# A change to a kernel

A Trainium2 kernel in raw Bass. Each change is traced through the code before it is run; then its result is given, and at the end why.

## The inputs

From the reference program:

~~~python
kernel_name = 'mk_conv_attn_hybrid_d2_conv_nhwc256_r2_bd814d'
~~~

The reference program's inputs, by name, type and shape:

~~~text
x: float32 [4, 32, 32, 128]
L0_conv_Wq: float32 [128, 128]
L0_conv_Wk: float32 [128, 128]
L0_conv_Wv: float32 [128, 128]
L0_conv_w_lr: float32 [128]
L0_conv_w_forget: float32 [128]
L0_conv_w_eta: float32 [128]
L0_conv_w1_0: float32 [128, 256]
L0_conv_w2_0: float32 [256, 128]
L0_conv_w1_1: float32 [128, 256]
L0_conv_w2_1: float32 [256, 128]
L1_attn_Wt: float32 [128, 32]
L1_attn_Wx: float32 [128, 32]
L1_attn_bh: float32 [32]
L1_attn_Wa: float32 [32, 1]
L1_attn_ba: float32 [1]
L1_ffn_Wr: float32 [128, 8]
L1_ffn_br: float32 [8]
L1_ffn_ln_g: float32 [8, 128]
L1_ffn_ln_b: float32 [8, 128]
L1_ffn_W1: float32 [8, 128, 512]
L1_ffn_b1: float32 [8, 512]
L1_ffn_W2: float32 [8, 512, 128]
L1_ffn_b2: float32 [8, 128]
~~~

## The kernel

This version passes the check below. Parts that the changes do not touch are left out, as marked.

~~~python
from contextlib import ExitStack
import concourse.bass as bass
from concourse import mybir
F32 = mybir.dt.float32
BF16 = mybir.dt.bfloat16
ALU = mybir.AluOpType
ACT = mybir.ActivationFunctionType
AX = mybir.AxisListType
B, T, C, D = 4, 32, 32, 128
S = T * C
NT = B * S // 128
DE = 256
# ... lines 13 to 15 left out
E = 8
H = 512
# ... lines 18 to 20 left out
C_ID, C_MEAN, C_GRP, C_BAND, C_EDGE, C_RANK, C_SEL = 0, 128, 256, 384, 544, 800, 808
C_ALL = C_SEL + 512
PARAMS = ("21", "11", "10", "20")
def prepare(nc, st, sb, inp, consts):
    sem = lambda name: st.enter_context(nc.semaphore(name))
# ... lines 26 to 28 left out
    with ExitStack() as ctx:
# ... lines 30 to 35 left out
        mv = ctx.enter_context(nc.sbuf_tensor("mv", [128, B, 2], F32))
# ... lines 37 to 46 left out
        load_x, load_c, load_w, load_p = sem("load_x"), sem("load_c"), sem("load_w"), sem("load_p")
# ... lines 48 to 56 left out
        with nc.Block() as block:
            @block.sync
            def _(sp):
# ... lines 60 to 63 left out
                sp.dma_start(sb["x1"][:, :, :], inp["x"].rearrange("b t c d -> (b t c) d").rearrange("(n p) d -> p n d", p=128)).then_inc(sb["load_xb"], 16)
            @block.scalar
            def _(act):
                for a, k in ((0, "L0_conv_Wq"), (128, "L0_conv_Wk"), (256, "L0_conv_Wv")):
                    act.dma_start(wcat[:, a:a + 128], inp[k]).then_inc(load_w, 16)
                for i, k in enumerate(("L0_conv_w_lr", "L0_conv_w_forget", "L0_conv_w_eta")):
                    act.dma_start(wcat[:, 384 + i:385 + i], inp[k].rearrange("(d a) -> d a", a=1)).then_inc(load_w, 16)
# ... lines 71 to 75 left out
                for g in range(T // 4):
                    act.wait_ge(xt_done, g + 1)
                    nc.scalar.copy(xf[:, 4 * g:4 * g + 4, :, :].rearrange("p t b c -> p (t b c)"), ps[g % 4][:, :]).then_inc(xf_ready, 1)
# ... lines 79 to 83 left out
                def k_turned(g):
                    act.wait_ge(qk_turned, 2 * g + 2)
                    nc.scalar.copy(sb["kf"][:, 4 * g:4 * g + 4, :].rearrange("p t n -> p (t n)"), ps[6 + g % 2][:, :]).then_inc(qk_ready, 1)
                for t in range(T):
                    act.wait_ge(proj_done, t + 1)
                    nc.scalar.copy(proj[:, t, :], ps[t % 4][:, 0:NP]).then_inc(proj_ready, 1)
# ... lines 90 to 103 left out
            def _(pe):
                cst = sb["cst"]
                ident = cst[:, C_ID:C_ID + 128]
                pe.wait_ge(load_c, 16)
                pe.wait_ge(load_x, 64)
                for t in range(T):
                    if t % 4 == 0 and t >= 16:
                        pe.wait_ge(xf_ready, t // 4 - 3)
                    i = nc.tensor.transpose(ps[(t // 4) % 4][:, 128 * (t % 4):128 * (t % 4) + 128], xs[:, t, :], ident)
# ... lines 113 to 119 left out
                pe.wait_ge(load_w, 16 * 6)
# ... lines 121 to 131 left out
                for g in range(T // 4):
# ... lines 133 to 135 left out
                    for j in range(2):
                        if g >= 2:
                            pe.wait_ge(q_copied, g - 1)
                        for i in range(4):
                            t = 4 * g + i
                            src = proj[:, t, 0:128] if j == 0 else sb["ktok"][:, t, :]
                            m = nc.tensor.transpose(ps[4 + 2 * j + g % 2][:, 128 * i:128 * i + 128], src, ident)
# ... lines 143 to 148 left out
            def _(dve):
# ... lines 150 to 157 left out
                for b in range(B):
                    i = nc.vector.bn_aggr(mv[:, b, :], bst[:, b, :, :].rearrange("p h s -> p (h s)"))
                i.then_inc(gn_chain, 1)
                dve.wait_ge(gn_chain, 2)
                nc.vector.tensor_copy(me[:, :, 0], mv[:, :, 0])
                for b in range(B):
                    i = nc.vector.scalar_tensor_tensor(out=me[:, b, 1:2], in0=mv[:, b, 0:1], scalar=mv[:, b, 0:1],
                                                       in1=mv[:, b, 1:2], op0=ALU.mult, op1=ALU.add)
# ... lines 166 to 173 left out
                nc.vector.scalar_tensor_tensor(out=gvar[:, :], in0=gvar[:, :], scalar=1e-5, in1=ge[:, :, 1],
                                               op0=ALU.add, op1=ALU.add).then_inc(gn_chain, 1)
# ... lines 176 to 181 left out
                for b in range(B):
                    nc.vector.tensor_scalar(xg[:, :, b, :], xf[:, :, b, :], grs[:, b:b + 1], gneg[:, b:b + 1],
                                            ALU.mult, ALU.add).then_inc(xg_ready, 1)
                for c in range(NCK):
                    st_ = slice(CH * c, CH * c + CH)
                    dve.wait_ge(sq_ready, c + 1)
                    nc.vector.tensor_reduce(ss[:, st_, :], squares(c).rearrange("p t (j f) -> p t j f", j=2), AX.X, ALU.add).then_inc(nrm_chain, 1)
# ... lines 189 to 197 left out
                for b in range(B):
                    nc.vector.tensor_copy(sb["coef"][:, :, b], gates[:, b, 1, :])
                    nc.vector.tensor_scalar(sb["coef"][:, :, 4 + b], gates[:, b, 0, :], -1.0, 1.0, ALU.mult, ALU.add)
# ... lines 201 to 207 left out
def learn(nc, st, sb):
    sem = lambda name: st.enter_context(nc.semaphore(name))
    with ExitStack() as ctx:
        def buf(name, shape):
            return ctx.enter_context(nc.sbuf_tensor("l_" + name, shape, F32))
# ... lines 213 to 226 left out
        def bank(name, n=1):
            return ctx.enter_context(nc.psum_tensor("lp_" + name, [128, 512 * n], F32))
# ... lines 229 to 235 left out
        wt_done, wt_ready = sem("l_wt"), sem("l_wt_ready")
# ... lines 237 to 259 left out
        def rotated(engine, forward, backward):
            forward(-1, grads=False)
            with engine.Fori(0, T - 1) as t:
# ... lines 263 to 266 left out
        with nc.Block() as block:
            @block.gpsimd
            def _(pool):
# ... lines 270 to 274 left out
                def ahead(t, k, i):
                    pool.wait_ge(em_ready, t * 3 + i)
                    pool.wait_ge(q_ready, t * 3 + i)
                    nc.gpsimd.tensor_tensor(P[k][:, :, :], P[k][:, :, :], eM[k][:, :, :], ALU.add).then_inc(p_ready, 1)
                def forward(p, grads=True, steps=True):
                    if grads:
                        ahead(p, "11", 3)
                        pool.wait_ge(q21_ready, p + 1)
                        for h in range(2):
                            pool.wait_ge(mom_ready, p * 8 + 8 + G21 + h + 1)
                            nc.gpsimd.tensor_tensor(W["21"][:, half(h), :], Q21[:, half(h), :], M["21"][:, half(h), :], ALU.add).then_inc(w_ready["21"], 1)
# ... lines 286 to 303 left out
            def _(act):
# ... lines 305 to 316 left out
                def feature(t, n, dst, width):
                    act.wait_ge(turned, t * 6 + n)
                    nc.scalar.copy(dst[:, :], ps_t[:, 0:width]).then_inc(gf_ready, 1)
                def wt(t, n, k, h):
                    act.wait_ge(wt_done, t * 6 + n + h + 1)
                    nc.scalar.copy(flat(WT[k][:, half(h), :]), wt_bank(k, h)).then_inc(wt_ready, 1)
                def masked(dst, src, ready):
                    for b in range(B):
                        i = nc.scalar.copy(dst[rows(b), b, :], src[rows(b), :])
# ... lines 326 to 332 left out
                def forward(p, grads=True, steps=True):
# ... lines 334 to 340 left out
                    nc.scalar.copy(cf[:, :], step_of(t, "coef")).then_inc(cf_in, 1)
# ... lines 342 to 352 left out
                def backward(t):
# ... lines 354 to 368 left out
                    for b in range(B):
                        i = nc.scalar.copy(km[rows(b), b, :], sb["ktok"][rows(b), bass.ds(t, 1), :].rearrange("p a n -> p (a n)"))
# ... lines 371 to 373 left out
                    nc.scalar.copy(g0c[:, :], g[0][:, :]).then_inc(g0c_ready, 1)
# ... lines 375 to 378 left out
                for k, p in (("20", ps_a), ("21", ps_t)):
                    for b in range(B):
                        i = nc.scalar.copy(W[k][:, b, :], p[:, 0:256])
# ... lines 382 to 386 left out
            def _(dve):
                def momentum(t, k, n, b):
                    dve.wait_ge(grad_done, t * 8 + n + b // 2 + 1)
                    i = nc.vector.scalar_tensor_tensor(out=M[k][:, b, :], in0=M[k][:, b, :], scalar=cf[:, b:b + 1],
                                                       in1=grad_bank(n, b // 2)[:, 256 * (b % 2):256 * (b % 2) + 256],
                                                       op0=ALU.mult, op1=ALU.add)
                    if b % 2:
                        i.then_inc(mom_ready, 1)
                def update(t, k, n, i, h):
                    dve.wait_ge(p_ready, t * 3 + i)
                    dve.wait_ge(grad_done, t * 8 + n + h + 1)
                    nc.vector.tensor_tensor(flat(W[k][:, half(h), :]), flat(P[k][:, half(h), :]), grad_bank(n, h), ALU.add).then_inc(w_ready[k], 1)
                def momentum_after(t, k, n, h):
                    nc.vector.tensor_tensor(flat(M[k][:, half(h), :]), flat(eM[k][:, half(h), :]), grad_bank(n, h), ALU.add).then_inc(mom_ready, 1)
                def slope_in(t, l):
                    dve.wait_ge(pre_ready, t * 4 + 2 * l + 2)
                    nc.vector.scalar_tensor_tensor(out=u[l][:, :], in0=aq[l][:, :], scalar=1.0, in1=ca[l][:, :],
                                                   op0=ALU.add, op1=ALU.mult).then_inc(u_ready[l], 1)
                    nc.vector.scalar_tensor_tensor(out=dd[l][:, :], in0=aq[l][:, :], scalar=1.0 / 3.0, in1=ca[l][:, :],
                                                   op0=ALU.add, op1=ALU.mult).then_inc(u_ready[l], 1)
                def slope_out(t, l):
                    dve.wait_ge(tanh_ready[l], t * 2 + 2)
                    dve.wait_ge(u_ready[l], t * 2 + 2)
                    nc.vector.scalar_tensor_tensor(out=dd[l][:, :], in0=tq[l][:, :], scalar=-1.0, in1=dd[l][:, :],
                                                   op0=ALU.add, op1=ALU.mult).then_inc(slope_ready[l], 1)
                    dve.wait_ge(slope_ready[l], t * 2 + 1)
                    nc.vector.scalar_tensor_tensor(out=gp[l][:, :], in0=th[l][:, :], scalar=0.5, in1=dd[l][:, :],
                                                   op0=ALU.mult, op1=ALU.add).then_inc(slope_ready[l], 1)
                def slope_times(t, l, p, n):
                    dve.wait_ge(slope_ready[l], t * 2 + 2)
                    dve.wait_ge(mm_done, t * 7 + n)
                    nc.vector.scalar_tensor_tensor(out=da[l][:, :], in0=gp[l][:, :], scalar=0.5, in1=p[:, 0:256],
                                                   op0=ALU.add, op1=ALU.mult).then_inc(chain, 1)
                def forward(p, grads=True, steps=True):
# ... lines 421 to 431 left out
                    if steps:
                        dve.wait_ge(mm_done, t * 7 + H1)
                        nc.vector.tensor_tensor(h1[:, :], ps_h[:, 0:128], step_of(t, "ktok"), ALU.add).then_inc(chain, 1)
                    if grads:
                        update(p, "11", G11, 3, 1)
                    if steps:
                        dve.wait_ge(chain, t * 6 + K_H1)
                        dve.wait_ge(cf_in, t + 1)
                        nc.vector.scalar_tensor_tensor(out=hv[:, :], in0=h1[:, :], scalar=cf[:, 8:9], in1=step_of(t, "vs"),
                                                       op0=ALU.mult, op1=ALU.subtract).then_inc(chain, 1)
# ... lines 442 to 449 left out
                def backward(t):
# ... lines 451 to 453 left out
                    nc.vector.scalar_tensor_tensor(out=dp[:, :], in0=ps_h[:, 0:128], scalar=cf[:, 8:9], in1=hv[:, :],
                                                   op0=ALU.mult, op1=ALU.add).then_inc(chain, 1)
# ... lines 456 to 459 left out
                    nc.vector.tensor_tensor(dh1[:, :], ps_h[:, 0:128], dp[:, :], ALU.add).then_inc(chain, 1)
# ... lines 461 to 476 left out
            def _(pe):
                ident = sb["cst"][:, C_ID:C_ID + 128]
# ... lines 479 to 490 left out
                def turn(x, width):
                    for h in range(width // 128):
                        i = nc.tensor.transpose(ps_t[:, 128 * h:128 * h + 128], x[:, 128 * h:128 * h + 128], ident)
                    i.then_inc(turned, 1)
                def turn_w(k, h):
                    for j in range(4):
                        i = nc.tensor.transpose(wt_bank(k, h)[:, 128 * j:128 * j + 128],
                                                W[k][:, 2 * h + j // 2, 128 * (j % 2):128 * (j % 2) + 128], ident)
                    i.then_inc(wt_done, 1)
# ... lines 500 to 504 left out
                def forward(p, grads=True, steps=True):
# ... lines 506 to 532 left out
                    if steps:
                        pe.wait_ge(wt_ready, t * 6 + X20 + 2)
# ... lines 535 to 549 left out
                def backward(t):
# ... lines 551 to 554 left out
                    pe.wait_ge(wt_ready, t * 6 + X21 + 2)
# ... lines 556 to 566 left out
                    pe.wait_ge(wt_ready, t * 6 + X11 + 2)
# ... lines 568 to 577 left out
                for k, p in (("20", ps_a), ("21", ps_t)):
                    for h in range(2):
                        i = nc.tensor.transpose(p[:, 128 * h:128 * h + 128], sb["first" + k][:, 128 * h:128 * h + 128], ident)
# ... lines 581 to 583 left out
def read_out(nc, st, sb, inp):
    sem = lambda name: st.enter_context(nc.semaphore(name))
    with ExitStack() as ctx:
        def buf(name, shape):
            return ctx.enter_context(nc.sbuf_tensor("r_" + name, shape, F32))
# ... lines 589 to 592 left out
        bst = buf("bst", [128, NT, 6])
        ps_a0, ps_a1 = (ctx.enter_context(nc.psum_tensor("rp_a" + n, [128, 1024], F32)) for n in "01")
        ps_h, ps_z, ps_x = (ctx.enter_context(nc.psum_tensor("rp_" + n, [128, 512], F32)) for n in "hzx")
# ... lines 596 to 605 left out
        with nc.Block() as block:
# ... lines 607 to 610 left out
                        act.wait_ge(a0_done, k + 1)
                        if k >= 2:
                            act.wait_ge(h_done, k - 1)
                        nc.scalar.activation(g0[k % 2][:, :], ps_a0[:, :], ACT.Gelu_apprx_tanh).then_inc(g0_ready, 1)
                    if k >= 2:
                        n = k - 2
                        act.wait_ge(a1_done, n + 1)
                        if n >= 2:
                            act.wait_ge(z_done, n - 1)
                        nc.scalar.activation(g1[n % 2][:, :], ps_a1[:, :], ACT.Gelu_apprx_tanh).then_inc(g1_ready, 1)
# ... lines 621 to 627 stand in the diff
                    m.then_inc(wm_turned, 1)
                for k in range(N + 4):
                    if k < N:
                        pe.wait_ge(wf_ready, 1)
                        if k >= 1:
                            pe.wait_ge(g0_ready, k)
                        for h in range(2):
# ... lines 635 to 640 stand in the diff
                        pe.wait_ge(g0_ready, n + 1)
                        if n >= 1:
                            pe.wait_ge(h_ready, n)
                        for h in range(2):
                            i = nc.tensor.matmul(ps_h[:, :], wf["20"][:, 128 * h:128 * h + 128], g0[n % 2][:, 512 * h:512 * h + 512],
                                                 start=h == 0, stop=h == 1)
                        i.then_inc(h_done, 1)
                    if 2 <= k <= N + 1:
                        n = k - 2
                        pe.wait_ge(wf_ready, 3)
# ... lines 651 to 657 left out
                    if 3 <= k <= N + 2:
# ... lines 659 to 663 left out
                        for h in range(2):
                            i = nc.tensor.matmul(ps_z[:, :], wf["21"][:, 128 * h:128 * h + 128], g1[n % 2][:, 512 * h:512 * h + 512],
                                                 start=h == 0, stop=h == 1)
                        i.then_inc(z_done, 1)
                    if 4 <= k:
# ... lines 669 to 672 left out
                        for i in range(4):
                            m = nc.tensor.transpose(ps_x[:, 128 * i:128 * i + 128], z[n % 2][:, 128 * i:128 * i + 128], ident)
                        m.then_inc(x_done, 1)
            @block.vector
            def _(dve):
                for i, k in enumerate(order):
                    w = wm.get(k, wf[k])
                    nc.vector.tensor_reduce(w[:, :], sb["w" + k][:, :, :].rearrange("p b n -> p n b"), AX.X, ALU.add).then_inc(wf_sum, 1)
                    dve.wait_ge(wf_sum, i + 1)
                    nc.vector.tensor_scalar(w[:, :], w[:, :], 1.0 / B, None, ALU.mult).then_inc(wf_ready, 1)
                    if k in wm:
                        dve.wait_ge(wm_turned, 1 if k == "20" else 2)
                        nc.vector.tensor_copy(wf[k][:, :], ps_z[:, 0:256] if k == "20" else ps_x[:, 0:256]).then_inc(wt_copied, 1)
                for k in range(1, N + 5):
                    if k <= N:
# ... lines 688 to 692 left out
                        nc.vector.tensor_tensor(h1[n % 4][:, :], ps_h[:, :], q(n), ALU.add).then_inc(h_ready, 1)
                    if 3 <= k <= N + 2:
# ... lines 695 to 699 left out
                        nc.vector.tensor_tensor(z[n % 2][:, :], ps_z[:, :], h1[n % 4][:, :], ALU.add).then_inc(z_ready, 1)
                    if 4 <= k <= N + 3:
# ... lines 702 to 704 left out
                        x1 = sb["x1"][:, 4 * n:4 * n + 4, :].rearrange("p t f -> p (t f)")
                        nc.vector.tensor_tensor(x1, ps_x[:, :], x1, ALU.add).then_inc(x1_ready, 1)
                    if 5 <= k:
                        n = k - 5
                        dve.wait_ge(x1_ready, n + 1)
                        for i in range(4):
                            m = nc.vector.bn_stats(bst[:, 4 * n + i, :], sb["x1"][:, 4 * n + i, :])
                        m.then_inc(st_ready, 1)
                        dve.wait_ge(st_ready, n + 1)
                        for i in range(4):
                            m = nc.vector.bn_aggr(sb["mv"][:, 4 * n + i, :], bst[:, 4 * n + i, :])
                        m.then_inc(mv_ready, 1)
def attend(nc, st, sb, inp):
    sem = lambda name: st.enter_context(nc.semaphore(name))
    HALF = WIN // 2
    QL, QN = WIN - 1, (WIN - 1) + S + WIN
    R = 8
    GR = WIN // 4
    SPAN = S + WIN
    NTB = S // 128
    with ExitStack() as ctx:
        def buf(name, shape):
            return ctx.enter_context(nc.sbuf_tensor("t_" + name, shape, F32))
        xl = buf("xl", [128, NT, 128])
        xlf = buf("xlf", [128, NT * 128])
# ... lines 730 to 733 left out
        hs = [buf(f"h{i}", [128, SPAN]) for i in range(R)]
# ... lines 735 to 741 left out
        std, rstd = buf("std", [128, NT]), buf("rstd", [128, NT])
        bst = buf("bst", [128, NT, 6])
# ... lines 744 to 765 left out
        def add(ns, eng, i):
# ... lines 767 to 769 left out
            nc_out = hs[i % R][:, :].rearrange("p (g i) -> p g i", i=WIN)
# ... lines 771 to 773 left out
            ns.tensor_tensor(nc_out, qv, kv, ALU.add).then_inc(sum_ready[on_pool(i)], 1)
        with nc.Block() as block:
# ... lines 776 to 791 left out
            def _(pool):
# ... lines 793 to 804 left out
                for i in range(WIN):
                    if on_pool(i):
                        add(nc.gpsimd, pool, i)
            @block.scalar
            def _(act):
                act.wait_ge(ve, 1)
                nc.scalar.activation(std[:, :], std[:, :], ACT.Sqrt).then_inc(std_ready, 1)
                for g in range(NT // 4):
                    act.wait_ge(xl_turned, g + 1)
                    nc.scalar.copy(xlf[:, 512 * g:512 * g + 512], ps[g % 2][:, :]).then_inc(xlf_ready, 1)
                act.wait_ge(cleared, 4)
                act.wait_ge(load, 16 * 7)
                for h in range(2):
# ... lines 818 to 820 left out
                    nc.scalar.copy(kp[:, HALF + 512 * h:HALF + 512 * h + 512], ps[4 + h][:, :]).then_inc(qk_ready, 1)
                for i in range(WIN):
                    act.wait_ge(sum_ready[on_pool(i)], nth(i))
                    t0 = -starts(order[i])[1]
                    nc.scalar.activation(hs[i % R][:, t0:t0 + S], hs[i % R][:, t0:t0 + S], ACT.Tanh).then_inc(tanh_ready, 1)
                act.wait_ge(e_done, GR)
                for h in range(2):
                    nc.scalar.copy(es[:, 512 * h:512 * h + 512], ps_e[:, 512 * h:512 * h + 512]).then_inc(es_ready, 1)
                act.wait_ge(soft, 3)
                nc.scalar.activation(e[:, :, :, :], e[:, :, :, :], ACT.Exp).then_inc(exp_ready, 1)
                for n in range(NTB):
# ... lines 832 to 834 left out
                    nc.scalar.copy(at1[n % 2][:, :], ps[n % 2][:, :])
                    nc.scalar.copy(at2[n % 2][:, :], ps[2 + n % 2][0:32, :]).then_inc(at_ready, 1)
            @block.tensor
            def _(pe):
                ident = sb["cst"][:, C_ID:C_ID + 128]
                for g in range(NT // 4):
# ... lines 841 to 843 left out
                    for i in range(4):
                        m = nc.tensor.transpose(ps[g % 2][:, 128 * i:128 * i + 128], xl[:, 4 * g + i, :], ident)
                    m.then_inc(xl_turned, 1)
                pe.wait_ge(load, 16 * 7)
                pe.wait_ge(xlf_ready, NT // 4)
# ... lines 849 to 855 left out
                for r in range(GR):
                    pe.wait_ge(tanh_ready, 4 * r + 4)
                    for h in range(2):
                        for g in range(4):
                            i = 4 * r + g
                            t0 = -starts(order[i])[1] + 512 * h
                            m = nc.tensor.matmul(ps_e[32 * g:32 * g + 32, 512 * h:512 * h + 512], wag[:, r, :],
                                                 hs[i % R][:, t0:t0 + 512], start=r == 0, stop=r == GR - 1)
                    m.then_inc(e_done, 1)
                pe.wait_ge(es_ready, 2)
                for n in range(NTB):
                    m = nc.tensor.transpose(ps_e[:, 128 * n:128 * n + 128], es[:, 128 * n:128 * n + 128], ident)
# ... lines 868 to 870 left out
                for k in range(NTB + 1):
                    if k < NTB:
# ... lines 873 to 876 left out
                        for b in range(B):
                            nc.tensor.transpose(ps[n % 2][:, 128 * b:128 * b + 128], am[n % 2][:, b, 0:128], ident)
                        for b in range(B):
                            m = nc.tensor.transpose(ps[2 + n % 2][0:32, 128 * b:128 * b + 128], am[n % 2][:, b, 128:160], ident)
# ... lines 881 to 893 left out
            def _(dve):
                mv = sb["mv"]
                nc.vector.tensor_scalar(std[:, :], mv[:, :, 1], 1e-5, None, ALU.add).then_inc(ve, 1)
# ... lines 897 to 899 left out
                for n in range(NT):
                    nc.vector.tensor_scalar(xl[:, n, :], sb["x1"][:, n, :], mv[:, n, 0:1], rstd[:, n:n + 1],
                                            ALU.subtract, ALU.mult).then_inc(xl_ready, 1)
                dve.wait_ge(qk_ready, 2)
                for i in range(WIN):
                    if not on_pool(i):
                        add(nc.vector, dve, i)
# ... lines 907 to 909 left out
                for b in range(B):
                    m = nc.vector.scalar_tensor_tensor(out=e[:, :, b, :], in0=pe_[:, :, b, :], scalar=ba[:, 0:1], in1=edge,
                                                       op0=ALU.add, op1=ALU.add)
# ... lines 913 to 918 left out
                nc.vector.tensor_tensor(er, er, bc, ALU.subtract).then_inc(soft, 1)
                dve.wait_ge(exp_ready, 1)
                nc.vector.tensor_reduce(mx[:, :], er, AX.X, ALU.add).then_inc(soft, 1)
# ... lines 922 to 927 left out
                x1v = sb["x1"][:, :, :].rearrange("p (b n) f -> p b n f", b=B)
                for k in range(NTB + 3):
# ... lines 930 to 936 left out
                    if 2 <= k < NTB + 2:
                        n = k - 2
                        dve.wait_ge(v_done, n + 1)
                        nc.vector.tensor_tensor(x1v[:, :, n, :], ps[4 + n % 2][:, :].rearrange("p (b f) -> p b f", b=B),
                                                x1v[:, :, n, :], ALU.add).then_inc(x2_ready, 1)
                    if k >= 3:
                        n = k - 3
                        dve.wait_ge(x2_ready, n + 1)
                        for b in range(B):
                            m = nc.vector.bn_stats(bst[:, NTB * b + n, :], sb["x1"][:, NTB * b + n, :])
                        m.then_inc(st_ready, 1)
                        dve.wait_ge(st_ready, n + 1)
                        for b in range(B):
                            m = nc.vector.bn_aggr(mv[:, NTB * b + n, :], bst[:, NTB * b + n, :])
                        m.then_inc(mv_ready, 1)
                dve.wait_ge(mv_ready, NTB)
def experts(nc, st, sb, inp, out):
    sem = lambda name: st.enter_context(nc.semaphore(name))
    NH = H // 128
    with ExitStack() as ctx:
        def buf(name, shape, dt=F32):
            return ctx.enter_context(nc.sbuf_tensor("f_" + name, shape, dt))
# ... lines 959 to 965 stand in the diff
        m1, mk = buf("m1", [128, NT]), buf("mk", [128, NT])
# ... lines 967 to 972 stand in the diff
        w1g = [buf(f"w1g{i}", [128, H]) for i in range(2)]
        w1s, w2s = [split(f"w1s{i}", [128, H]) for i in range(2)], [split(f"w2s{i}", [128, NH, 128]) for i in range(2)]
        xs = split("xs", [128, NT * 128])
        hs = [split(f"hs{i}", [128, NH, 512]) for i in range(2)]
        w2 = [buf(f"w2{i}", [128, NH, 128]) for i in range(2)]
        hb = [buf(f"hb{i}", [128, NH]) for i in range(2)]
        hh = [buf(f"hh{i}", [128, NH, 512]) for i in range(2)]
        PRODUCTS = ((0, 0), (0, 1), (1, 0))
        ps_h = [ctx.enter_context(nc.psum_tensor(f"fp_h{i}", [128, 512], F32)) for i in range(4)]
        ps_y = [ctx.enter_context(nc.psum_tensor(f"fp_y{i}", [128, 512], F32)) for i in range(2)]
        ps_r, ps_b = (ctx.enter_context(nc.psum_tensor("fp_" + n, [128, 512], F32)) for n in "rb")
        x_hi, x_lo, w_hi, w_lo, h_hi, h_lo = (sem("f_" + n) for n in ("xhi", "xlo", "whi", "wlo", "hhi", "hlo"))
        load, load_w, stored = sem("f_load"), [sem("f_lw0"), sem("f_lw1")], sem("f_out")
        nrm, sq1 = sem("f_nrm"), sem("f_sq")
        xn_ready, xn_turned, xnf_ready = sem("f_xn"), sem("f_turn"), sem("f_xnf")
        lg_done, rt, ex_ready = sem("f_lg"), sem("f_rt"), sem("f_ex")
        wt_done, wt_ready, bt_done, bt_used = sem("f_wt"), sem("f_wtr"), sem("f_bt"), sem("f_btu")
# ... lines 990 to 996 stand in the diff
            @block.sync
            def _(sp):
                sp.dma_start(wr[:, :], inp["L1_ffn_Wr"]).then_inc(load, 16)
                sp.dma_start(br[:, :], inp["L1_ffn_br"].partition_broadcast(128)).then_inc(load, 16)
                sp.dma_start(b2[:, :], inp["L1_ffn_b2"]).then_inc(load, 16)
                sp.dma_start(rowp[0:E, :], inp["L1_ffn_ln_g"]).then_inc(load, 16)
                sp.dma_start(rowp[E:2 * E, :], inp["L1_ffn_ln_b"]).then_inc(load, 16)
                sp.dma_start(rowp[2 * E:NROW, :], inp["L1_ffn_b1"].rearrange("e (h p) -> (e h) p", p=128)).then_inc(load, 16)
                for e in range(E):
                    if e >= 2:
                        sp.wait_ge(w_lo, 2 * (e - 1))
                        sp.wait_ge(hb_done, e - 1)
                    sp.dma_start(w1[e % 2][:, :], inp["L1_ffn_W1"][e]).then_inc(load_w[e % 2], 16)
                    sp.dma_start(w2[e % 2][:, :, :], inp["L1_ffn_W2"][e].rearrange("(h p) d -> p h d", p=128)).then_inc(load_w[e % 2], 16)
                ov = out.rearrange("b t c d -> (b t c) d").rearrange("(n p) d -> p n d", p=128)
                for n in range(NCH):
                    sp.wait_ge(y_used, 4 * (NN - NCH + n + 1))
                    sp.dma_start(ov[:, 4 * n:4 * n + 4, :], sb["x1"][:, 4 * n:4 * n + 4, :]).then_inc(stored, 16)
                sp.wait_ge(stored, 16 * NCH)
            @block.scalar
            def _(act):
                act.wait_ge(nrm, 1)
                nc.scalar.activation(std[:, :], std[:, :], ACT.Sqrt).then_inc(sq1, 1)
                act.wait_ge(nrm, 5)
                nc.scalar.activation(s2[:, :], v2[:, :], ACT.Sqrt).then_inc(sq1, 1)
                for g in range(NT // 4):
                    act.wait_ge(xn_turned, g + 1)
# ... lines 1024 to 1031 stand in the diff
                    if n >= 2:
                        act.wait_ge(h_lo, 2 * (n - 1))
                    for h in range(NH):
                        act.wait_ge(h_done, NH * n + h + 1)
                        nc.scalar.activation(hh[n % 2][:, h, :], ps_h[h][:, :], ACT.Gelu, bias=hb[e % 2][:, h:h + 1]).then_inc(h_ready, 1)
                    if n >= 2:
                        act.wait_ge(y_done, n - 1)
                    for a in range(2):
# ... lines 1040 to 1048 stand in the diff
                    pool.wait_ge(w_ready, e + 1)
                    pool.wait_ge(load_w[e % 2], 32 * (e // 2 + 1))
                    if e >= 2:
                        pool.wait_ge(y_done, NCH * (e - 1))
                    for i, (w, ws) in enumerate(((w1g, w1s), (w2, w2s))):
                        w, (hi, lo) = w[e % 2], ws[e % 2]
                        w, hi, lo = (x[(slice(None),) * (2 + i)] for x in (w, hi, lo))
# ... lines 1056 to 1061 stand in the diff
                pe.wait_ge(load, 96)
                nc.tensor.transpose(ps_b[:, 0:NROW], rowp[:, :], ident[0:NROW, 0:NROW]).then_inc(col_done, 1)
                for g in range(NT // 4 + 1):
                    if g < NT // 4:
                        if g >= 2:
# ... lines 1067 to 1089 stand in the diff
                        n = 4 * g + i
                        m = nc.tensor.matmul(ps_b[:, 128 * i:128 * i + 128], wt8[:, 128 * n:128 * n + 128], b2[:, :], start=True, stop=True)
                    m.then_inc(bt_done, 1)
                pe.wait_ge(lg_copied, 1)
                for k in range(NN + 1):
                    if k < NN:
                        n, e = k, k // NCH
                        if n % NCH == 0:
                            pe.wait_ge(load_w[e % 2], 32 * (e // 2 + 1))
# ... lines 1099 to 1106 stand in the diff
                            pe.wait_ge(x_lo, n + 1)
                        for h in range(NH):
                            if n >= 1:
                                pe.wait_ge(h_ready, NH * (n - 1) + h + 1)
                            for i, (a, c) in enumerate(PRODUCTS):
# ... lines 1112 to 1121 stand in the diff
                        pe.wait_ge(h_lo, 2 * (n + 1))
                        if n >= 2:
                            pe.wait_ge(y_used, 4 * (n - 1))
                        for i in range(4):
                            for h in range(NH):
                                for j, (a, c) in enumerate(PRODUCTS):
# ... lines 1128 to 1133 stand in the diff
                def prepare_w(e):
                    if e >= 2:
                        dve.wait_ge(w_lo, 2 * (e - 1))
                    dve.wait_ge(load_w[e % 2], 32 * (e // 2 + 1))
# ... lines 1138 to 1144 stand in the diff
                dve.wait_ge(nrm, 2)
                nc.vector.tensor_tensor(v2[:, :], r1[:, :], r1[:, :], ALU.mult).then_inc(nrm, 1)
                dve.wait_ge(nrm, 3)
                nc.vector.tensor_tensor(v2[:, :], v2[:, :], mv[:, :, 1], ALU.mult).then_inc(nrm, 1)
                dve.wait_ge(nrm, 4)
                nc.vector.tensor_scalar(v2[:, :], v2[:, :], 1e-5, None, ALU.add).then_inc(nrm, 1)
                dve.wait_ge(sq1, 2)
                nc.vector.reciprocal(r12[:, :], s2[:, :]).then_inc(nrm, 1)
                dve.wait_ge(nrm, 6)
# ... lines 1154 to 1166 stand in the diff
                dve.wait_ge(col_ready, 1)
                prepare_w(0)
                for g in range(NT // 4):
# ... lines 1170 to 1175 stand in the diff
                    i.then_inc(rt, 1)
                    dve.wait_ge(rt, step[0])
                def per_tile(v):
                    return v.rearrange("p (n a) -> p n a", a=1).to_broadcast([128, NT, E])
                def per_expert(v):
                    return v.rearrange("p (a e) -> p a e", a=1).to_broadcast([128, NT, E])
                rank = per_expert(sb["cst"][:, C_RANK:C_RANK + E])
                dve.wait_ge(lg_done, 1)
                link(nc.vector.tensor_tensor(lg[:, :, :], ps_r[:, 0:NT * E].rearrange("p (n e) -> p n e", e=E), per_tile(s2[:, :]), ALU.mult))
                dve.sem_inc(lg_copied, 1)
                link(nc.vector.tensor_tensor(lg[:, :, :], lg[:, :, :], per_expert(br[:, :]), ALU.add))
                link(nc.vector.tensor_reduce(m1[:, :], lg[:, :, :], AX.X, ALU.max))
                link(nc.vector.tensor_tensor(key[:, :, :], lg[:, :, :], per_tile(m1[:, :]), ALU.is_ge))
                link(nc.vector.tensor_tensor(key[:, :, :], key[:, :, :], rank, ALU.mult))
                link(nc.vector.tensor_reduce(mk[:, :], key[:, :, :], AX.X, ALU.max))
                link(nc.vector.tensor_tensor(sel[:, :, :], key[:, :, :], per_tile(mk[:, :]), ALU.is_ge))
                link(nc.vector.scalar_tensor_tensor(out=lg2[:, :, :], in0=sel[:, :, :], scalar=-3.0e38, in1=lg[:, :, :],
                                                    op0=ALU.mult, op1=ALU.add))
                link(nc.vector.tensor_reduce(mk[:, :], lg2[:, :, :], AX.X, ALU.max))
                link(nc.vector.tensor_tensor(key[:, :, :], lg2[:, :, :], per_tile(mk[:, :]), ALU.is_ge))
                link(nc.vector.tensor_tensor(key[:, :, :], key[:, :, :], rank, ALU.mult))
                link(nc.vector.tensor_tensor(ex[:, :, :], lg[:, :, :], per_tile(m1[:, :]), ALU.subtract))
                link(nc.vector.tensor_reduce(mk[:, :], key[:, :, :], AX.X, ALU.max))
                link(nc.vector.tensor_tensor(key[:, :, :], key[:, :, :], per_tile(mk[:, :]), ALU.is_ge))
                link(nc.vector.tensor_tensor(sel[:, :, :], sel[:, :, :], key[:, :, :], ALU.add))
                dve.wait_ge(ex_ready, 1)
                nc.vector.tensor_tensor(ex[:, :, :], ex[:, :, :], sel[:, :, :], ALU.mult).then_inc(shares, 1)
                dve.wait_ge(shares, 1)
                nc.vector.tensor_reduce(m1[:, :], ex[:, :, :], AX.X, ALU.add).then_inc(shares, 1)
                dve.wait_ge(shares, 2)
                nc.vector.reciprocal(m1[:, :], m1[:, :]).then_inc(shares, 1)
# ... lines 1207 to 1215 stand in the diff
                            dve.wait_ge(h_hi, 2 * k + a + 1)
                            nc.vector.tensor_tensor(hs[k % 2][1][:, 2 * a:2 * a + 2, :], hh[k % 2][:, 2 * a:2 * a + 2, :],
                                                    hs[k % 2][0][:, 2 * a:2 * a + 2, :], ALU.subtract).then_inc(h_lo, 1)
                    if k == 0:
                        continue
                    n = k - 1
# ... lines 1222 to 1232 stand in the diff
                    for i in range(4):
                        j = 4 * (n % NCH) + i
                        nc.vector.scalar_tensor_tensor(out=sb["x1"][:, j, :], in0=ps_y[n % 2][:, 128 * i:128 * i + 128],
                                                       scalar=sel[:, j, e:e + 1], in1=sb["x1"][:, j, :],
                                                       op0=ALU.mult, op1=ALU.add).then_inc(y_used, 1)
def build(nc, inp, consts, out, stop=None, dbg=None):
    with ExitStack() as st:
        sb = {}
        def alloc(name, shape, dt=F32, stack=st):
            sb[name] = stack.enter_context(nc.sbuf_tensor("s_" + name, shape, dt))
        alloc("cst", [128, C_ALL])
        alloc("x1", [128, NT, 128])
        alloc("mv", [128, NT, 2])
# ... lines 1246 to 1279 left out
def shape_constants():
# ... lines 1281 to 1292 left out
    c[:, C_RANK:C_RANK + E] = E - np.arange(E)
# ... lines 1294 to 1314 left out
~~~

## The check

Each version is built for the chip and then run in the instruction-level simulator with its race detector on. The run must end, and the outputs must be finite and agree with the reference within bounds. A version can fail by a data race, a semaphore race, a deadlock, NaN or inf, wrong values, a read of memory that it has not written, or a refusal by the build. The simulator fills memory that was never written with NaN and refuses most reads of bytes that still belong to an earlier tile.

## Change 1, to the kernel above

~~~diff
--- before.py
+++ after.py
@@ -621,7 +621,7 @@
             @block.tensor
             def _(pe):
                 ident = sb["cst"][:, C_ID:C_ID + 128]
-                for i, k, p in ((2, "20", ps_z), (4, "21", ps_x)):
+                def turn_mean(i, k, p):
                     pe.wait_ge(wf_ready, i)
                     for h in range(2):
                         m = nc.tensor.transpose(p[:, 128 * h:128 * h + 128], wm[k][:, 128 * h:128 * h + 128], ident)
@@ -635,6 +635,10 @@
                             i = nc.tensor.matmul(ps_a0[:, 512 * h:512 * h + 512], wf["10"][:, 128 * h:128 * h + 128], q(k),
                                                  start=True, stop=True)
                         i.then_inc(a0_done, 1)
+                    if k == 0:
+                        turn_mean(2, "20", ps_z)
+                    if k == 1:
+                        turn_mean(4, "21", ps_x)
                     if 1 <= k <= N:
                         n = k - 1
                         pe.wait_ge(wt_copied, 1)
@@ -959,7 +963,7 @@
         def split(name, shape):
             return [buf(name + part, shape, BF16) for part in ("_hi", "_lo")]
         std, r1, v2, s2, r12 = (buf(n, [128, NT]) for n in ("std", "r1", "v2", "s2", "r12"))
-        xn = buf("xn", [128, 4, 128])
+        xn = buf("xn", [128, 8, 128])
         xnf = buf("xnf", [128, NT * 128])
         wr, br = buf("wr", [128, E]), buf("br", [128, E])
         lg, key, sel, ex, lg2 = (buf(n, [128, NT, E]) for n in ("lg", "key", "sel", "ex", "lg2"))
@@ -967,6 +971,7 @@
         wt8 = buf("wt8", [E, NT * 128])
         b2 = buf("b2", [E, 128])
         NROW = 2 * E + E * NH
+        HB = NT * E
         rowp, colp = buf("rowp", [NROW, 128]), buf("colp", [128, NROW])
         lng, lnb, b1t = colp[:, 0:E], colp[:, E:2 * E], colp[:, 2 * E:NROW].rearrange("p (e h) -> p e h", h=NH)
         w1 = [buf(f"w1{i}", [128, H]) for i in range(2)]
@@ -990,7 +995,7 @@
         w_ready, hb_done, hb_ready = sem("f_w"), sem("f_hbd"), sem("f_hb")
         h_done, h_ready, y_done, y_used = sem("f_h"), sem("f_hr"), sem("f_y"), sem("f_yu")
         col_done, col_ready, lg_copied = sem("f_cold"), sem("f_col"), sem("f_lgc")
-        xn_used, shares = sem("f_xnu"), sem("f_shares")
+        shares = sem("f_shares")
         NCH = S * B // 512
         NN = E * NCH
         with nc.Block() as block:
@@ -1024,8 +1029,6 @@
                     nc.scalar.copy(xnf[:, 512 * g:512 * g + 512], ps_y[g % 2][:, :]).then_inc(xnf_ready, 1)
                     act.wait_ge(xnf_ready, g + 1)
                     nc.scalar.copy(xs[0][:, 512 * g:512 * g + 512], xnf[:, 512 * g:512 * g + 512]).then_inc(x_hi, 1)
-                act.wait_ge(rt, 12)
-                nc.scalar.activation(ex[:, :, :], ex[:, :, :], ACT.Exp).then_inc(ex_ready, 1)
                 for n in range(NN):
                     e = n // NCH
                     act.wait_ge(hb_ready, e + 1)
@@ -1040,9 +1043,12 @@
                         act.wait_ge(h_ready, NH * n + 2 * a + 2)
                         nc.scalar.copy(hs[n % 2][0][:, 2 * a:2 * a + 2, :], hh[n % 2][:, 2 * a:2 * a + 2, :]).then_inc(h_hi, 1)
                     if n == 0:
-                        for g in range(NT // 4):
-                            act.wait_ge(wt_done, g + 1)
-                            nc.scalar.copy(wt8[:, 512 * g:512 * g + 512], ps_y[g % 2][0:E, :]).then_inc(wt_ready, 1)
+                        act.wait_ge(rt, 12)
+                        nc.scalar.activation(ex[:, :, :], ex[:, :, :], ACT.Exp).then_inc(ex_ready, 1)
+                    if 1 < n <= NT // 4 + 1:
+                        g = n - 2
+                        act.wait_ge(wt_done, g + 1)
+                        nc.scalar.copy(wt8[:, 512 * g:512 * g + 512], ps_r[0:E, :]).then_inc(wt_ready, 1)
             @block.gpsimd
             def _(pool):
                 for e in range(E):
@@ -1056,6 +1062,11 @@
                         nc.gpsimd.tensor_copy(hi, w).then_inc(w_hi, 1)
                         pool.wait_ge(w_hi, 2 * e + i + 1)
                         nc.gpsimd.tensor_tensor(lo, w, hi, ALU.subtract).then_inc(w_lo, 1)
+                    if e == 0:
+                        for a in range(2):
+                            pool.wait_ge(h_hi, a + 1)
+                            nc.gpsimd.tensor_tensor(hs[0][1][:, 2 * a:2 * a + 2, :], hh[0][:, 2 * a:2 * a + 2, :],
+                                                    hs[0][0][:, 2 * a:2 * a + 2, :], ALU.subtract).then_inc(h_lo, 1)
             @block.tensor
             def _(pe):
                 ident = sb["cst"][:, C_ID:C_ID + 128]
@@ -1067,23 +1078,22 @@
                             pe.wait_ge(xnf_ready, g - 1)
                         for i in range(4):
                             pe.wait_ge(xn_ready, 4 * g + i + 1)
-                            m = nc.tensor.transpose(ps_y[g % 2][:, 128 * i:128 * i + 128], xn[:, i, :], ident)
-                            m.then_inc(xn_used, 1) if i < 3 else m.then_inc(xn_turned, 1)
+                            m = nc.tensor.transpose(ps_y[g % 2][:, 128 * i:128 * i + 128], xn[:, 4 * (g % 2) + i, :], ident)
+                        m.then_inc(xn_turned, 1)
                     if g >= 1:
                         pe.wait_ge(xnf_ready, g)
                         for n in range(4 * g - 4, 4 * g):
                             m = nc.tensor.matmul(ps_r[:, E * n:E * n + E], xnf[:, 128 * n:128 * n + 128], wr[:, :], start=True, stop=True)
                 m.then_inc(lg_done, 1)
-                def turn_weights():
+                def turn_weights(g):
                     pe.wait_ge(rt, 16)
-                    for g in range(NT // 4):
-                        if g >= 2:
-                            pe.wait_ge(wt_ready, g - 1)
-                        for i in range(4):
-                            m = nc.tensor.transpose(ps_y[g % 2][0:E, 128 * i:128 * i + 128], sel[:, 4 * g + i, :], ident)
-                        m.then_inc(wt_done, 1)
+                    if g >= 1:
+                        pe.wait_ge(wt_ready, g)
+                    for i in range(4):
+                        m = nc.tensor.transpose(ps_r[0:E, 128 * i:128 * i + 128], sel[:, 4 * g + i, :], ident)
+                    m.then_inc(wt_done, 1)
                 def output_bias(g):
-                    pe.wait_ge(wt_ready, NT // 4)
+                    pe.wait_ge(wt_ready, g + 1)
                     if g >= 1:
                         pe.wait_ge(bt_used, g)
                     for i in range(4):
@@ -1099,8 +1109,9 @@
                             pe.wait_ge(col_ready, 1)
                             if e >= 1:
                                 pe.wait_ge(hb_ready, e)
+                                pe.wait_ge(wt_ready, min(NT // 4, NCH * e - 1))
                             for h in range(NH):
-                                m = nc.tensor.matmul(ps_r[:, h:h + 1], w1[e % 2][:, 128 * h:128 * h + 128], lnb[:, e:e + 1], start=True, stop=True)
+                                m = nc.tensor.matmul(ps_r[:, HB + h:HB + h + 1], w1[e % 2][:, 128 * h:128 * h + 128], lnb[:, e:e + 1], start=True, stop=True)
                             m.then_inc(hb_done, 1)
                             pe.wait_ge(w_lo, 2 * e + 1)
                         if e == 0:
@@ -1112,10 +1123,6 @@
                                 m = nc.tensor.matmul(ps_h[h][:, :], w1s[e % 2][a][:, 128 * h:128 * h + 128],
                                                      xs[c][:, 512 * (n % NCH):512 * (n % NCH) + 512], start=i == 0, stop=i == 2)
                             m.then_inc(h_done, 1)
-                    if k == 0:
-                        turn_weights()
-                    if 1 <= k <= NT // 4:
-                        output_bias(k - 1)
                     if k >= 1:
                         n, e = k - 1, (k - 1) // NCH
                         pe.wait_ge(w_lo, 2 * e + 2)
@@ -1128,6 +1135,11 @@
                                     m = nc.tensor.matmul(ps_y[n % 2][:, 128 * i:128 * i + 128], hs[n % 2][a][:, h, 128 * i:128 * i + 128],
                                                          w2s[e % 2][c][:, h, :], start=(h, j) == (0, 0), stop=(h, j) == (NH - 1, 2))
                         m.then_inc(y_done, 1)
+                    if 2 <= k < NT // 4 + 2:
+                        output_bias(k - 2)
+                    if 1 <= k <= NT // 4:
+                        pe.wait_ge(hb_ready, k // NCH + 1)
+                        turn_weights(k - 1)
             @block.vector
             def _(dve):
                 mv = sb["mv"]
@@ -1138,7 +1150,7 @@
                     nc.vector.tensor_scalar(w1g[e % 2][:, :], w1[e % 2][:, :], lng[:, e:e + 1], None, ALU.mult).then_inc(w_ready, 1)
                 def prepare_b(e):
                     dve.wait_ge(hb_done, e + 1)
-                    nc.vector.tensor_tensor(hb[e % 2][:, :], ps_r[:, 0:NH], b1t[:, e, :], ALU.add).then_inc(hb_ready, 1)
+                    nc.vector.tensor_tensor(hb[e % 2][:, :], ps_r[:, HB:HB + NH], b1t[:, e, :], ALU.add).then_inc(hb_ready, 1)
                 nc.vector.tensor_scalar(std[:, :], mv[:, :, 1], 1e-5, None, ALU.add).then_inc(nrm, 1)
                 dve.wait_ge(sq1, 1)
                 nc.vector.reciprocal(r1[:, :], std[:, :]).then_inc(nrm, 1)
@@ -1154,13 +1166,9 @@
                 nc.vector.tensor_tensor(r12[:, :], r12[:, :], r1[:, :], ALU.mult).then_inc(nrm, 1)
                 dve.wait_ge(nrm, 7)
                 for n in range(NT):
-                    if n >= 4:
-                        g, i = (n - 4) // 4, (n - 4) % 4
-                        if i < 3:
-                            dve.wait_ge(xn_used, 3 * g + i + 1)
-                        else:
-                            dve.wait_ge(xn_turned, g + 1)
-                    nc.vector.tensor_scalar(xn[:, n % 4, :], sb["x1"][:, n, :], mv[:, n, 0:1], r12[:, n:n + 1],
+                    if n >= 8 and n % 4 == 0:
+                        dve.wait_ge(xn_turned, (n - 8) // 4 + 1)
+                    nc.vector.tensor_scalar(xn[:, n % 8, :], sb["x1"][:, n, :], mv[:, n, 0:1], r12[:, n:n + 1],
                                             ALU.subtract, ALU.mult).then_inc(xn_ready, 1)
                 dve.wait_ge(col_done, 1)
                 nc.vector.tensor_copy(colp[:, :], ps_b[:, 0:NROW]).then_inc(col_ready, 1)
@@ -1170,6 +1178,7 @@
                     dve.wait_ge(x_hi, g + 1)
                     nc.vector.tensor_tensor(xs[1][:, 512 * g:512 * g + 512], xnf[:, 512 * g:512 * g + 512],
                                             xs[0][:, 512 * g:512 * g + 512], ALU.subtract).then_inc(x_lo, 1)
+                prepare_b(0)
                 step = [0]
                 def link(i):
                     step[0] += 1
@@ -1207,9 +1216,9 @@
                 dve.wait_ge(shares, 3)
                 nc.vector.tensor_tensor(sel[:, :, :], ex[:, :, :], per_tile(m1[:, :]), ALU.mult).then_inc(rt, 1)
                 for k in range(NN + 1):
-                    if k % NCH == 0 and k < NN:
+                    if k % NCH == 0 and 0 < k < NN:
                         prepare_b(k // NCH)
-                    if k < NN:
+                    if 0 < k < NN:
                         if k >= 2:
                             dve.wait_ge(y_done, k - 1)
                         for a in range(2):
@@ -1222,11 +1231,14 @@
                     e = n // NCH
                     if n % NCH == 1 and e + 1 < E:
                         prepare_w(e + 1)
-                    if n < NT // 4:
-                        dve.wait_ge(bt_done, n + 1)
-                        x = sb["x1"][:, 4 * n:4 * n + 4, :].rearrange("p n f -> p (n f)")
+                    if 2 <= n < NT // 4 + 2:
+                        g = n - 2
+                        dve.wait_ge(bt_done, g + 1)
+                        dve.wait_ge(y_used, 4 * g + 4)
+                        x = sb["x1"][:, 4 * g:4 * g + 4, :].rearrange("p n f -> p (n f)")
                         nc.vector.tensor_tensor(x, ps_b[:, :], x, ALU.add).then_inc(bt_used, 1)
-                        dve.wait_ge(bt_used, n + 1)
+                    if NCH <= n < 2 * NCH:
+                        dve.wait_ge(bt_used, n - NCH + 1)
                     dve.wait_ge(y_done, n + 1)
                     if n >= NCH:
                         dve.wait_ge(y_used, 4 * (n - NCH + 1))
~~~

### Trace

1. The diff in order.
 - `read_out`, PE: the loop over `(2, "20", ps_z), (4, "21", ps_x)` becomes `turn_mean`, called at k = 0 and k = 1; touches `wm`, `ps_z`, `ps_x`, `wf_ready`, `wm_turned`.
 - `experts`, buffers: `xn` grows from 4 to 8 tiles; `HB = NT * E`; `xn_used` goes.
 - ACT: the Exp of `ex` moves behind the gelus and copies of n = 0; the `wt8` copies move to n = 2..9 and read `ps_r[0:E, :]`.
 - Pool: at e = 0 it makes `hs[0][1]`, incrementing `h_lo`.
 - PE: transposes read `xn[:, 4 * (g % 2) + i, :]`; `turn_weights(g)` writes `ps_r`; `output_bias(g)` waits `wt_ready` g + 1; the hidden bias goes to `ps_r[:, HB + h]`; a new `wt_ready` wait; both helpers move behind the y products.
 - DVE: `prepare_b` reads at `HB`; the `xn` waits change; `prepare_b(0)` moves in front of the routing; k = 0 of the main loop makes no `h_lo`; the bias add shifts to n = 2..9 with new waits.

2. Constants: S = 1024, NT = 4·1024/128 = 32, NT // 4 = 8, NCH = 4096/512 = 8, NN = 64, NH = 4, E = 8, HB = 256.

3. `turn_mean`. At k = 0 PE issues the a0 products behind `wf_ready` 1, then waits `wf_ready` 2, transposes "20" and raises `wm_turned` to 1. DVE waits for that 1 and goes on to "21". At k = 1 PE first needs `g0_ready` 1, which ACT gives from `a0_done` 1 with no DVE in between, then waits `wf_ready` 4. DVE reaches 4 without needing anything later from PE, then waits `wm_turned` 2, which PE supplies there. Can the new place overwrite a product? `ps_z` is first used by products at k = 3 and `ps_x` at k = 4, both later in PE's queue than both turns. The lines with the `wt_copied` waits at k = 3 are left out; those waits are not in the diff. No cycle appears here.

4. `xn`. DVE writes slot n % 8; tile n = 4g + i lands in 4·(g % 2) + i, which is the slot PE reads. First trips: n = 0..7 fill eight slots unguarded. At n = 8 the wait is `xn_turned` 1, so group 0 has been read; at n = 28 it is (28 − 8)//4 + 1 = 6, so group 5 has been read, which held slots 4..7. The increment rides the last transpose of the group; the Trainium skill's TensorE page says MATMULs start and complete in program order, so it covers the other three. Does the deletion of `xn_used` leave a waiter? The only wait on it was in the removed block. The growth is 4·128·4 = 2048 bytes a partition, small.

5. `ps_r` columns. Logits fill 8·32 = 256 columns, 0..255, and the hidden bias fills 256..259 of 512, in range and within one bank. The overlap is thus gone by address. Does that also remove an ordering? Before the loop PE still has, at the level of the block, `pe.wait_ge(lg_copied, 1)`: this line lies between the hunk that ends at old line 1089 and the one that starts at 1099, so it stays as printed.

6. Who raises `lg_copied`? The only increment in the printed text of `experts` is DVE's `dve.sem_inc(lg_copied, 1)`, placed after the first `link(...)` that multiplies the logits by `per_tile(s2[:, :])`. No other engine raises it.

7. What does DVE do before that line? In the new order: normalisation, 32 `xn` tiles, `colp`, `prepare_w(0)`, eight `x_lo` subtractions, then the added `prepare_b(0)`, then the routing. `prepare_b(0)` begins `dve.wait_ge(hb_done, e + 1)`, that is `hb_done` >= 1.

8. Who raises `hb_done` to 1? PE, in `m.then_inc(hb_done, 1)` after the four matmuls into `ps_r[:, HB + h:HB + h + 1]`, at k = 0 where n % NCH == 0. That is inside `for k in range(NN + 1)`, behind `pe.wait_ge(lg_copied, 1)` on the same queue. Question: can PE get past that wait in another way, or raise `hb_done` earlier? The preceding PE work is the `ps_b` transpose, the `xn` transposes and the logits; none touches `hb_done`. The helper definitions between issue nothing when defined.

9. The state by hand: PE ends with `lg_done` = 1 and stops at `lg_copied` >= 1 with value 0. DVE has `x_lo` = 8 and stops at `hb_done` >= 1 with value 0. Each engine's stream is in order, so neither passes its wait. ACT has set `xnf_ready` and `x_hi` to 8 and stops at `hb_ready` >= 1, which DVE's `prepare_b(0)` would give. Pool finishes the casts of e = 0 and stops at `h_hi` >= 1. SP waits at e = 2 for `w_lo` 2 (already reached) and `hb_done`... by `hb_done, e - 1` = 1, also stuck. A closed cycle: DVE on PE, PE on DVE.

10. Did the old order close it? There `prepare_b(0)` stood at k = 0 of DVE's main loop, after `sem_inc(lg_copied)`, so the wait was met first. The move takes it to the other side.

11. The remaining places, briefly. Pool's `h_lo` for n = 0 reaches 2 after `h_hi` 1 and 2, with SBUF operands only, legal for GpSimd. `turn_weights(g)` overwrites columns 256..259 at k = 1, behind `hb_ready` 1; for e = 1 the new wait is min(8, 7) = 7, meeting copies of g = 0..6, while turn 7 comes at k = 8 behind `hb_ready` 2. The bias add for g waits `y_used` 4g + 4, given by the earlier trip n = g. None of these is reached.

12. Weighing. The `read_out` move is the only changed work before the stall and no fault was found in it. The cycle of `hb_done` and `lg_copied` is met on every schedule, since both waits are unconditional and each has its sole giver behind the other. The forecast is a hang in `experts`, before the routing begins.

Verdict before the run: it deadlocks (chance of passing: 2 in 100).

### Result

The version deadlocked.

~~~text
DeadlockException: Deadlock detected!
simulate(): machine quiescent with 9 timeline(s) still parked — deadlock:
  Core 0: PE waits for DVE, DVE waits for PE.
  The program has branches, so an instruction said to be still to come may never run.
  Core 0: PE is stuck at I-3883 (EventSemaphore, just before kernel.py:1114): f_lgc (Sem234) is 0 and must be >= 1. DVE I-8424 (EventSemaphore, just before kernel.py:1195) would add 1, but comes 2 instructions after I-8420, where DVE is stuck.
  Core 0: DVE is stuck at I-8420 (TensorTensor, kernel.py:1153): f_hbd (Sem226) is 0 and must be >= 1. PE I-3887 (Matmult, kernel.py:1114) would add 1, but comes 4 instructions after I-3883, where PE is stuck; 7 more instructions would add to it.
  Core 0: ACT is stuck at I-2718 (EventSemaphore, just before kernel.py:1039): f_hb (Sem227) is 0 and must be >= 1. DVE I-8420 (TensorTensor, kernel.py:1153) would add 1, but DVE is stuck at it; 7 more instructions would add to it.
  Core 0: SP is stuck at I-2640 (DMACopy, kernel.py:1014): f_hbd (Sem226) is 0 and must be >= 1. PE I-3887 (Matmult, kernel.py:1114) would add 1, but comes 4 instructions after I-3883, where PE is stuck; 7 more instructions would add to it.
  Core 0: PL is stuck at I-3702 (TensorTensor, kernel.py:1068): f_hhi (Sem207) is 0 and must be >= 1. ACT I-2727 (TensorCopy, kernel.py:1044) would add 1, but comes 6 instructi
~~~

## Trying a fix

Steps 6 to 9: `f_lgc` 0 (PE, I-3883) and `f_hbd` 0 (DVE, I-8420) are their cycle; the message is cut inside PL's line. `prepare_b(0)` now precedes the logit read, so `lg_copied` can go. Step 11 missed a `wt_ready` cycle and an `h_lo` race, mended here too.

~~~diff
--- before.py
+++ after.py
@@ -995,5 +995,5 @@
         w_ready, hb_done, hb_ready = sem("f_w"), sem("f_hbd"), sem("f_hb")
         h_done, h_ready, y_done, y_used = sem("f_h"), sem("f_hr"), sem("f_y"), sem("f_yu")
-        col_done, col_ready, lg_copied = sem("f_cold"), sem("f_col"), sem("f_lgc")
+        col_done, col_ready = sem("f_cold"), sem("f_col")
         shares = sem("f_shares")
         NCH = S * B // 512
@@ -1046,6 +1046,6 @@
                         act.wait_ge(rt, 12)
                         nc.scalar.activation(ex[:, :, :], ex[:, :, :], ACT.Exp).then_inc(ex_ready, 1)
-                    if 1 < n <= NT // 4 + 1:
-                        g = n - 2
+                    if 1 <= n <= NT // 4:
+                        g = n - 1
                         act.wait_ge(wt_done, g + 1)
                         nc.scalar.copy(wt8[:, 512 * g:512 * g + 512], ps_r[0:E, :]).then_inc(wt_ready, 1)
@@ -1101,5 +1101,4 @@
                         m = nc.tensor.matmul(ps_b[:, 128 * i:128 * i + 128], wt8[:, 128 * n:128 * n + 128], b2[:, :], start=True, stop=True)
                     m.then_inc(bt_done, 1)
-                pe.wait_ge(lg_copied, 1)
                 for k in range(NN + 1):
                     if k < NN:
@@ -1192,5 +1191,4 @@
                 dve.wait_ge(lg_done, 1)
                 link(nc.vector.tensor_tensor(lg[:, :, :], ps_r[:, 0:NT * E].rearrange("p (n e) -> p n e", e=E), per_tile(s2[:, :]), ALU.mult))
-                dve.sem_inc(lg_copied, 1)
                 link(nc.vector.tensor_tensor(lg[:, :, :], lg[:, :, :], per_expert(br[:, :]), ALU.add))
                 link(nc.vector.tensor_reduce(m1[:, :], lg[:, :, :], AX.X, ALU.max))
@@ -1222,4 +1220,6 @@
                         if k >= 2:
                             dve.wait_ge(y_done, k - 1)
+                        if k == 1:
+                            dve.wait_ge(h_lo, 2)
                         for a in range(2):
                             dve.wait_ge(h_hi, 2 * k + a + 1)
~~~

Turns over the logits still wait for `rt` 16. At k = 8, PE's `wt_ready` 7 needed ACT's n = 8 copy, itself behind `hb_ready` 2; copying g = n - 1 gives it at n = 7. DVE's k = 1 `h_lo` increments were unordered with Pool's two; the new wait orders them. The copy now meets its turn in the same trip, but that turn needs only ACT work already issued. A further hidden race is the remaining risk. Chance of passing: 87 in 100.

The patched version failed with a data race.

~~~text
RaceCondition: Single-core race (core 0)
READ(f_sel) without proper synchronization with prior op WRITE(f_sel) which is DVE instruction #1504, but this READ is only synchronized with DVE instructions through #1503.
Prior Instruction I-8458 : DVE TensorTensor wait:S[f_shares]>=3 out=[dt.float32@f_sel_set:[[256, 128], [1, 256]]] in=[dt.float32@f_ex_set:[[256, 128], [1, 256]], dt.float32@f_m1_set:[[32, 128], [1, 32], [0, 8]]] op=AluOpType.mult  update:S[f_rt]++1
[cut]
~~~

### A second try, on top of the first

The first patch cleared the deadlock; a race that it hid now shows. The message is cut before it names the reader. It reports that a read of `f_sel` is synchronised only through DVE #1503, while #1504, I-8458, writes `sel` and raises `rt` to 16 (15 links plus one). PE's transposes wait for `rt` 16, so the likely reader is DVE's y add, `scalar=sel[:, j, e:e + 1]`. Before change 1, its trip n = 0 first waited `bt_done` 1, which PE gave after waiting `rt` 16 and turning `sel`. Change 1 delays that wait to n = 2 and puts `turn_weights(0)` behind the y products, so `y_done` 1 proves nothing about `rt` 16. A repair needs DVE to wait for its own completed write; right after I-8458 one wait covers every trip.

~~~diff
--- before.py
+++ after.py
@@ -1214,4 +1214,5 @@
                 dve.wait_ge(shares, 3)
                 nc.vector.tensor_tensor(sel[:, :, :], ex[:, :, :], per_tile(m1[:, :]), ALU.mult).then_inc(rt, 1)
+                dve.wait_ge(rt, 16)
                 for k in range(NN + 1):
                     if k % NCH == 0 and 0 < k < NN:
~~~

The wait follows DVE's own increment, and all sixteen come from DVE, so it always ends and cannot deadlock. It orders the write of `sel` before the adds of n = 0 and n = 1 and all later ones. The adds into `x1` stay covered by `y_used` and `bt_used`, and the rewritten `ps_r` by `hb_ready` and `wt_ready`. What remains is another ordering that the old `bt_done` wait carried unseen. Chance of passing: 90 in 100.

The patched version passed the check.

The passing run confirms the wait for `rt` 16 together with the first patch; the patched version was not run on a chip. It cures the read of `sel`. The same wait just before the first y add would do too, and would leave DVE's k = 1 `h_lo` work free of it. The try is too strict where it says that a repair needs DVE to wait for its own write: a wait for an increment that another engine gives after its own wait for `rt` 16 would also do, as the old `bt_done` wait did. No run tested the `h_lo` wait or the `g = n - 1` hunk alone. They give up the copy's extra trip and let Pool hold back DVE's k = 1.

## Why change 1 failed

The deciding rule for the deadlock comes from the code: two in-order streams each wait for an increment that stands behind the other's wait. In the passing kernel `prepare_b(0)` ran in DVE's main loop, after the `sem_inc`. A chip would hang as well: every increment of either semaphore stands behind the wait for the other, and the Trainium skill's hang page lists unsatisfiable semaphore waits as a usual cause.

The race has another rule. Queue order on one engine does not show that an earlier instruction's write has completed; a later reader needs a wait that covers that write, directly or through another engine, or an explicit drain between the two. The Trainium skill's VectorE page says that the pipeline drain does not make a same-engine read after write safe, a per-partition scalar operand included. The old `bt_done` wait carried this order through PE, so moving the bias add, together with putting the turns behind the y products, removed a protection of `sel` that its own lines never name.

The trace in hindsight. Steps 5 to 9 decided it; the message confirms the stalls in step 9. Step 11 is false where it passes the wait "meeting copies of g = 0..6". ACT's copy g = 6 stands at n = 8, behind `act.wait_ge(hb_ready, e + 1)` = 2, which needs `hb_done` 2, which PE gives only after `wt_ready` 7. Only six copies (n = 2..7) come first: a second deadlock, never reached by a run; `g = n - 1` in the patched version removes it.

Step 11 also says `h_lo` for n = 0 "reaches 2 after `h_hi` 1 and 2": DVE's n = 1 increments can supply the 2. They are ordered neither after PE's wait nor after Pool's increments, so this is a semaphore race by the rule, though no run reported it.

The trace lists the bias add's shift to n = 2..9 but does not ask what the old `bt_done` wait ordered for the y adds of n = 0 and n = 1. By the code the race on `sel` lay at n = 0; the cut message names no reader. The add of n = 1 was covered, since PE gives `y_done` 2 only after `turn_weights(0)`, which waits for `rt` 16.

Step 3 leans on left-out `wt_copied` lines; the passing run bears out its finding for `read_out`. Step 12 is false where it calls the `read_out` move the only changed work before the stall: the `xn` slots and waits of step 4 also run before it. The first message showed that they did not hang; the passing run clears them of a reported race too.

To carry over. When a wait is moved earlier on an engine, list the increments that engine now issues after it, and check that the wait's giver needs none of them. Apply the same test to every added wait, counting which loop trip issues the last needed increment. When a wait is moved later, list every read between its old and new place, and find what else orders each one after the write it needs, even a write by the same engine.
